# A change to a kernel

A Trainium2 kernel in raw Bass. Each change is traced through the code before it is run; then its result is given, and at the end why.

## The reference

~~~python
import numpy as np
import jax
import jax.numpy as jnp
def _softmax(x, axis=-1):
    return jax.nn.softmax(x, axis=axis)
def _gelu(x):
    return jax.nn.gelu(x, approximate=True)
def _silu(x):
    return jax.nn.silu(x)
def _sigmoid(x):
    return jax.nn.sigmoid(x)
def _layernorm(x, axis=-1, eps=1e-05):
    m = jnp.mean(x, axis=axis, keepdims=True)
    v = jnp.var(x, axis=axis, keepdims=True)
    return (x - m) / jnp.sqrt(v + eps)
def _scatter_add(tgt, idx, src, axis=0):
    return tgt.at[idx].add(src)
def _segment_sum(src, seg, n):
    return jax.ops.segment_sum(src, seg, n)
kernel_name = 'mk_prb_d1_jaxref_r4_4ef713'
def setup_inputs(seed: int=0):
    np.random.seed(seed)
    _w = jnp.asarray
    def _L0_attn_setup():
        import jax, jax.numpy as jnp
        import numpy as np
        H = 1024
        D = H // 4
        key = jax.random.key(seed)
        k1, k2, k3, k4, k5 = jax.random.split(key, 5)
        x = jax.random.normal(k1, (4, 1024, H), dtype=jnp.float32)
        s_in = 1.0 / np.sqrt(H)
        Wqkv = jax.random.normal(k2, (H, 3 * D), dtype=jnp.float32) * s_in
        bqkv = jax.random.normal(k3, (3 * D,), dtype=jnp.float32) * 0.01
        Wo = jax.random.normal(k4, (D, H), dtype=jnp.float32) * (1.0 / np.sqrt(D))
        bo = jax.random.normal(k5, (H,), dtype=jnp.float32) * 0.01
        return {'x': x, 'Wqkv': Wqkv, 'bqkv': bqkv, 'Wo': Wo, 'bo': bo}
    _L0_attn_in = _L0_attn_setup()
    def _L0_ffn_setup():
        import jax, jax.numpy as jnp
        import numpy as np
        HIDDEN = 1024
        INTER = 2752
        def _ternary_quantize(w):
            scale = jnp.mean(jnp.abs(w))
            return jnp.clip(jnp.round(w / scale), -1.0, 1.0) * scale
        key = jax.random.key(seed)
        kx, kg, ku, kd = jax.random.split(key, 4)
        x = jax.random.normal(kx, (2, 512, HIDDEN), dtype=jnp.float32)
        w_gate = _ternary_quantize(jax.random.normal(kg, (INTER, HIDDEN), dtype=jnp.float32) * 0.02)
        w_up = _ternary_quantize(jax.random.normal(ku, (INTER, HIDDEN), dtype=jnp.float32) * 0.02)
        w_down = _ternary_quantize(jax.random.normal(kd, (HIDDEN, INTER), dtype=jnp.float32) * 0.02)
        return {'x': x, 'w_gate': w_gate, 'w_up': w_up, 'w_down': w_down}
    _L0_ffn_in = _L0_ffn_setup()
    _d = {'L0_attn_x': _L0_attn_in['x'], 'L0_attn_Wqkv': _L0_attn_in['Wqkv'], 'L0_attn_bqkv': _L0_attn_in['bqkv'], 'L0_attn_Wo': _L0_attn_in['Wo'], 'L0_attn_bo': _L0_attn_in['bo'], 'L0_ffn_w_gate': _L0_ffn_in['w_gate'], 'L0_ffn_w_up': _L0_ffn_in['w_up'], 'L0_ffn_w_down': _L0_ffn_in['w_down']}
    _x0 = _d['L0_attn_x']
    _d['L0_attn_x'] = jax.random.normal(jax.random.fold_in(jax.random.key(seed), 1), (4, 512, 1024), dtype=_x0.dtype)
    del _x0
    return _d
def reference(L0_attn_x, L0_attn_Wqkv, L0_attn_bqkv, L0_attn_Wo, L0_attn_bo, L0_ffn_w_gate, L0_ffn_w_up, L0_ffn_w_down):
    def _L0_attn_ref(x, Wqkv, bqkv, Wo, bo):
        import jax, jax.numpy as jnp
        import numpy as np
        H = 1024
        D = H // 4
        B, S, C = x.shape
        d = C // 4
        qkv = jnp.einsum('bsc,cf->bsf', x, Wqkv) + bqkv
        qkv = qkv.reshape(B, S, 3, d)
        q, k, v = (qkv[:, :, 0], qkv[:, :, 1], qkv[:, :, 2])
        scale = 1.0 / jnp.sqrt(jnp.float32(d)).astype(x.dtype)
        attn = jnp.einsum('bqd,bkd->bqk', q, k) * scale
        attn = jax.nn.softmax(attn, axis=-1)
        out = jnp.einsum('bqk,bkd->bqd', attn, v)
        return jnp.einsum('bqd,dc->bqc', out, Wo) + bo
    def _L0_ffn_ref(x, w_gate, w_up, w_down):
        import jax, jax.numpy as jnp
        import numpy as np
        HIDDEN = 1024
        INTER = 2752
        def _ternary_quantize(w):
            scale = jnp.mean(jnp.abs(w))
            return jnp.clip(jnp.round(w / scale), -1.0, 1.0) * scale
        xf = x.astype(jnp.float32) / 128.0
        gate = jnp.einsum('bsh,ih->bsi', xf, w_gate)
        up = jnp.einsum('bsh,ih->bsi', xf, w_up)
        inter = jax.nn.silu(gate) * up
        inter_q = jnp.trunc(jnp.clip(inter * 128.0, -128.0, 127.0)).astype(jnp.int8)
        down = jnp.einsum('bsi,hi->bsh', inter_q.astype(jnp.float32), w_down)
        out = jnp.trunc(jnp.clip(down * 128.0, -128.0, 127.0)).astype(jnp.int8)
        return out
    x = L0_attn_x
    xn = _layernorm(x, axis=-1)
    x = x + _L0_attn_ref(xn, L0_attn_Wqkv, L0_attn_bqkv, L0_attn_Wo, L0_attn_bo) + _L0_ffn_ref(xn, L0_ffn_w_gate, L0_ffn_w_up, L0_ffn_w_down)
    return x
_drawn_inputs = setup_inputs
def setup_inputs(seed=0):
    import zlib
    import numpy as np
    out = dict(_drawn_inputs(seed))
    spreads = {}
    factors = {'L0_attn_bqkv': 5.074, 'L0_attn_bo': 5.771}
    for name, (base, spread) in spreads.items():
        noise = np.random.default_rng([zlib.crc32(name.encode()), seed]).standard_normal(out[name].shape)
        drawn = base * np.exp(spread * noise) if base else spread * noise
        out[name] = jnp.asarray(drawn.astype(out[name].dtype))
    for name, factor in factors.items():
        out[name] = (out[name] * factor).astype(out[name].dtype)
    return out
~~~

## The kernel

This version passes the check below. Parts that the changes do not touch are left out, as marked.

~~~python
from contextlib import ExitStack
import concourse.bass as bass
from concourse import mybir
ALU = mybir.AluOpType
ACT = mybir.ActivationFunctionType
F32 = mybir.dt.float32
F16 = mybir.dt.float16
AX_X = mybir.AxisListType.X
ABSMAX = bass.bass_isa.ReduceOp.absmax
P = 128
W_UNIT = 8192.0
X_UNIT = 1024.0
ROUND = 2.0 ** 23
TINY = 1e-30
EPS = 1e-5
ACT_Q = 128.0
def build(nc, x_tok, x_feat, w_qkv, b_qk, b_v, w_gu, w_gu_last, w_down, w_o, b_o, out):
    TOK, H = x_tok.shape
    KT = H // P
    CH = 512
    B = TOK // CH
    TT = CH // P
    NF = w_qkv.shape[1]
    DT = NF // 3
    D = DT * P
    NI = w_gu.shape[0]
    HALF = P // 2
    IT = NI + 1
    HT = H // P
    SOFT = float(D) ** -0.5
    GU = KT * P
    DN = IT * P
    with ExitStack() as ctx:
        def sb(name, shape, dt):
            return ctx.enter_context(nc.sbuf_tensor(name, shape, dt))
        def sem(name):
            return ctx.enter_context(nc.semaphore(name))
        xn = sb("xn", [P, B, 2, KT, CH], F16)
        act_q = sb("act_q", [P, IT, TOK], F16)
        attn_t = sb("attn_t", [P, DT, TOK], F32)
        gu_in = sb("gu_in", [P, 2, GU], F32)
        gu_hi = sb("gu_hi", [P, 2, 2, KT, P], F16)
        gu_lo = sb("gu_lo", [P, 2, 2, KT, P], F16)
        sig = sb("sig", [P, 2, CH], F32)
        mag = sb("mag", [P, 2, CH], F32)
        sgn = sb("sgn", [P, 2, CH], F16)
        rnd = sb("rnd", [P, CH], F32)
        tmp = sb("tmp", [P, CH], F32)
# ... lines 49 to 57 left out
        to_unit_n = sb("to_unit_n", [P, 2, 2], F32)
        unit = sb("unit", [P, 2, 2], F32)
        descale = sb("descale", [P, 2, 2], F32)
        stats = sb("stats", [P, TT, 2, 6], F32)
        mean_var = sb("mean_var", [P, TT, 2], F32)
        std = sb("std", [P, TT], F32)
        rstd = sb("rstd", [P, TT], F32)
# ... lines 65 to 73 left out
        def in_a(n):
            place[0] += n
            assert place[0] <= IT * TOK // 2
            return a32[:, place[0] - n:place[0]]
# ... lines 78 to 87 left out
        def in_xn(b):
            return xn[:, b, :, :, :].rearrange("p a k s -> p (a k s)")
        dn_in = in_xn(0).bitcast(F32)[:, 0:DN]
        wo_in = in_xn(0).bitcast(F32)[:, DN:DN + 2 * DT * P].rearrange("p (b d c) -> p b d c", b=2, d=DT)
        dn_hi = [in_xn(1 + i)[:, 0:DN].rearrange("p (i c) -> p i c", i=IT) for i in range(2)]
        dn_lo = [in_xn(1 + i)[:, DN:2 * DN].rearrange("p (i c) -> p i c", i=IT) for i in range(2)]
# ... lines 94 to 96 left out
        ps = ctx.enter_context(nc.psum_tensor("ps", [P, 8, CH], F32))
# ... lines 98 to 101 left out
        wo_in_ok = [sem(f"wo_in_ok{i}") for i in range(2)]
        xf_in_ok = [sem(f"xf_in_ok{i}") for i in range(2)]
        stored = [sem(f"stored{i}") for i in range(2)]
        wmax_ok, gmax_ok, wtop_ok, winv_ok, scales_ok = (
            sem("wmax_ok"), sem("gmax_ok"), sem("wtop_ok"), sem("winv_ok"), sem("scales_ok"))
        whi_ok, werr_ok, wlo_ok = sem("whi_ok"), sem("werr_ok"), sem("wlo_ok")
        stats_ok, mv_ok, std_ok, rstd_ok, rstd_x_ok, norm_ok = (
            sem("stats_ok"), sem("mv_ok"), sem("std_ok"), sem("rstd_ok"), sem("rstd_x_ok"), sem("norm_ok"))
        xt_ready, xhi_ok, xlo_ok = sem("xt_ready"), sem("xhi_ok"), sem("xlo_ok")
        qk_ready, qk_ok, v_ready, v_ok = sem("qk_ready"), sem("qk_ok"), sem("v_ready"), sem("v_ok")
        s_ready, max_ok, bias_ok, exp_ok = sem("s_ready"), sem("max_ok"), sem("bias_ok"), sem("exp_ok")
        inv_ok, prob_ok, pt_ready, pt_ok = sem("inv_ok"), sem("prob_ok"), sem("pt_ready"), sem("pt_ok")
        pv_ready, attn_ok = sem("pv_ready"), sem("attn_ok")
        gu_ready, silu_ok, inter_ok, mag_ok, sgn_ok = (
            sem("gu_ready"), sem("silu_ok"), sem("inter_ok"), sem("mag_ok"), sem("sgn_ok"))
        rnd_ok, over_ok, floor_ok, signed_ok, q_ok = (
            sem("rnd_ok"), sem("over_ok"), sem("floor_ok"), sem("signed_ok"), sem("q_ok"))
        dn_ready, res_ok, out_ok, bo_ok = sem("dn_ready"), sem("res_ok"), sem("out_ok"), sem("bo_ok")
        JOBS_B = IT * B
        QKV_B = 1
        DN_B = 1 + IT
        def parts(blk):
            return 2 * blk + (NF - 2)
        block = ctx.enter_context(nc.Block())
        @block.sync
        def _(sp):
            def load_x(b):
                for half in range(2):
                    sp.dma_start(x_in[:, 2 * half:2 * half + 2, :],
                                 x_tok[bass.ds(b * CH + half * 2 * P, 2 * P), :].rearrange("(t p) h -> p t h", p=P)
                                 ).then_inc(x_in_ok[half], 16)
            load_x(0)
            sp.dma_start(wqkv_in, w_qkv.rearrange("p f n -> p (f n)")).then_inc(wqkv_in_ok, 16)
            sp.dma_start(bqk[:, :], b_qk).then_inc(small_in, 16)
            sp.dma_start(bo[:, :], b_o).then_inc(small_in, 16)
            sp.dma_start(bv, b_v.partition_broadcast(P)).then_inc(small_in, 16)
            sp.dma_start(gu_in[:, :, :], w_gu[0]).then_inc(gu_in_ok, 16)
            with sp.Fori(1, B) as b:
                sp.wait_ge(xt_ready, b * TT)
                load_x(b)
            with sp.Fori(1, NI) as t:
                sp.wait_ge(wlo_ok, parts(t + QKV_B))
                sp.dma_start(gu_in[:, :, :], w_gu[bass.ds(t, 1)].rearrange("a p g n -> p (a g) n")).then_inc(gu_in_ok, 16)
            sp.wait_ge(wlo_ok, parts(NI + QKV_B))
            sp.dma_start(gu_in[:, 0, :], w_gu_last).then_inc(gu_in_ok, 16)
            sp.wait_ge(gu_ready, NI * B + 1)
            sp.dma_start(dn_in, w_down[0]).then_inc(dn_in_ok, 16)
            sp.dma_start(wo_in[:, 0, :, :], w_o[0]).then_inc(wo_in_ok[0], 16)
            sp.wait_ge(gu_ready, NI * B + B)
            sp.dma_start(xf_in[0], x_feat[0]).then_inc(xf_in_ok[0], 16)
            def load_down(h, par):
                sp.wait_ge(wlo_ok, parts(h + DN_B))
                sp.dma_start(dn_in, w_down[bass.ds(h, 1)].rearrange("a p n -> p (a n)")).then_inc(dn_in_ok, 16)
                sp.dma_start(wo_in[:, par, :, :],
                             w_o[bass.ds(h, 1)].rearrange("a p d c -> p (a d) c")).then_inc(wo_in_ok[par], 16)
                sp.dma_start(xf_in[par], x_feat[bass.ds(h, 1)].rearrange("a p n -> p (a n)")).then_inc(xf_in_ok[par], 16)
            def store(h, par):
                for c in range(B):
                    sp.wait_ge(out_ok, B * h + (c + 1))
                    sp.dma_start(out[bass.ds(h, 1)].rearrange("a p n -> p (a n)")[:, c * CH:(c + 1) * CH],
                                 out_sb[par][:, c * CH:(c + 1) * CH]).then_inc(stored[par], 16)
            load_down(1, 1)
            store(0, 0)
            with sp.Fori(0, (HT - 1 - 1) // 2) as pair:
                h = pair * 2 + 1
                load_down(h + 1, 0)
                store(h, 1)
                load_down(h + 2, 1)
                store(h + 1, 0)
            store(HT - 1, 1)
            for par in range(2):
                sp.wait_ge(stored[par], 16 * B * HT // 2)
        @block.gpsimd
        def _(pool):
            nc.gpsimd.memset(ident[:, :], 0.0).then_inc(ident0, 1)
            nc.gpsimd.memset(eps[:, :], EPS).then_inc(eps_ok, 1)
            pool.wait_ge(ident0, 1)
            nc.gpsimd.affine_select(out=ident[:, :], in_=ident[:, :], compare_op=ALU.not_equal, fill=1.0,
                                    base=0, pattern=[[-1, P]], channel_multiplier=1).then_inc(ident_ok, 1)
            for n in range(1 + IT + HT):
                pool.wait_ge(wmax_ok, n + 1)
                nc.gpsimd.partition_all_reduce(gmax[:, :], wmax[:, :], P, ABSMAX).then_inc(gmax_ok, 1)
        @block.tensor
        def _(pe):
            def xpart(b, part, k, lo, n):
                if isinstance(b, int):
                    return xn[:, b, part, k, lo:lo + n]
                return xn[:, bass.ds(b, 1), part, k, lo:lo + n].rearrange("p a s -> p (a s)")
            def transposes(b, after=True):
                for t in range(TT):
                    pe.wait_ge(norm_ok, b * TT + (t + 1))
                    if t >= 2:
                        pe.wait_ge(xhi_ok, b * TT + (t - 1))
                        pe.wait_ge(xlo_ok, b * TT + (t - 1))
                    for k in range(KT):
                        mm = nc.tensor.transpose(ps[:, 2 * (t % 2) + k // 4, (k % 4) * P:(k % 4 + 1) * P],
                                                 x_in[:, t, k * P:(k + 1) * P], ident[:, :])
                    mm.then_inc(xt_ready, 1)
# ... lines 200 to 223 left out
            def scores(b):
                pe.wait_ge(qk_ok, b * 4 + 4)
                for t in range(TT):
                    for d in range(DT):
                        mm = nc.tensor.matmul(ps[:, 4 + t, :], q_t[:, d, t * P:(t + 1) * P], k_t[:, d, :],
                                              start=(d == 0), stop=(d == DT - 1))
                    mm.then_inc(s_ready, 1)
            def attend(b):
                for t in range(TT):
                    pe.wait_ge(prob_ok, b * TT + (t + 1))
                    for j in range(TT):
                        mm = nc.tensor.transpose(ps[:, 4 + t, j * P:(j + 1) * P],
                                                 prob[:, t, j * P:(j + 1) * P], ident[:, :])
                    mm.then_inc(pt_ready, 1)
                pe.wait_ge(pt_ok, b * TT + TT)
                pe.wait_ge(v_ok, b * TT + TT)
                for d in range(DT):
                    for j in range(TT):
                        mm = nc.tensor.matmul(ps[:, d, :], v[:, j, d * P:(d + 1) * P], prob_t[:, j, :],
                                              start=(j == 0), stop=(j == TT - 1))
                    mm.then_inc(pv_ready, 1)
            pe.wait_ge(ident_ok, 1)
            transposes(0)
            pe.wait_ge(wlo_ok, NF)
            queries_keys(0)
            pe.wait_ge(qk_ok, 4)
            values(0)
            with pe.Fori(0, B - 1) as b:
                scores(b)
                pe.wait_ge(v_ok, b * TT + TT)
                transposes(b + 1)
                queries_keys(b + 1)
                pe.wait_ge(qk_ok, b * 4 + 8)
                attend(b)
                values(b + 1)
                pe.wait_ge(attn_ok, b * DT + DT)
            scores(B - 1)
            attend(B - 1)
            def gate_up(t, par, first=False):
                pe.wait_ge(wlo_ok, parts(t + (QKV_B + 1)))
                for c in range(B):
                    if not first:
                        pe.wait_ge(inter_ok, B * t + (c + 1 - B))
                    for g in range(2):
                        for k in range(KT):
                            nc.tensor.matmul(ps[:, 2 * c + g, :], gu_hi[:, par, g, k, :], xn[:, c, 0, k, :],
                                             start=(k == 0), stop=False)
                            nc.tensor.matmul(ps[:, 2 * c + g, :], gu_hi[:, par, g, k, :], xn[:, c, 1, k, :],
                                             start=False, stop=False)
                            mm = nc.tensor.matmul(ps[:, 2 * c + g, :], gu_lo[:, par, g, k, :], xn[:, c, 0, k, :],
                                                  start=False, stop=(k == KT - 1))
                    mm.then_inc(gu_ready, 1)
            pe.wait_ge(attn_ok, B * DT)
            gate_up(0, 0, first=True)
            with pe.Fori(0, (NI - 1) // 2) as pair:
                t = pair * 2 + 1
                gate_up(t, 1)
                gate_up(t + 1, 0)
            pe.wait_ge(wlo_ok, parts(IT + QKV_B))
            for c in range(B):
                pe.wait_ge(inter_ok, B * NI + (c + 1 - B))
                for k in range(KT):
                    nc.tensor.matmul(ps[:, 2 * c, :], gu_hi[:, 1, 0, k, :], xn[:, c, 0, k, :],
                                     start=(k == 0), stop=False)
                    nc.tensor.matmul(ps[:, 2 * c, :], gu_hi[:, 1, 0, k, :], xn[:, c, 1, k, :],
                                     start=False, stop=False)
                    mm = nc.tensor.matmul(ps[:, 2 * c, :], gu_lo[:, 1, 0, k, :], xn[:, c, 0, k, :],
                                          start=False, stop=(k == KT - 1))
                mm.then_inc(gu_ready, 1)
            def down(h, par, first=False):
                pe.wait_ge(wlo_ok, parts(h + (DN_B + 1)))
                for c in range(B):
                    if first:
                        pe.wait_ge(inter_ok, B * NI + (c + 1))
                    else:
                        pe.wait_ge(res_ok, B * h + (c + 1 - B))
                        pe.wait_ge(sgn_ok, B * h + (JOBS_B + c + 1 - B))
                    if first:
                        pe.wait_ge(q_ok, B * NI + (c + 1))
                    for i in range(IT):
                        n = P if i < NI else HALF
                        nc.tensor.matmul(ps[:, 2 * c, :], dn_hi[par][0:n, i, :], act_q[0:n, i, c * CH:(c + 1) * CH],
                                         start=(i == 0), stop=False)
                        nc.tensor.matmul(ps[:, 2 * c, :], dn_lo[par][0:n, i, :], act_q[0:n, i, c * CH:(c + 1) * CH],
                                         start=False, stop=(i == IT - 1))
                    if c == 0:
                        pe.wait_ge(wo_in_ok[par], wo_count[0])
                    for d in range(DT):
                        mm = nc.tensor.matmul(ps[:, 2 * c + 1, :], wo_in[:, par, d, :],
                                              attn_t[:, d, c * CH:(c + 1) * CH],
                                              start=(d == 0), stop=(d == DT - 1))
                    mm.then_inc(dn_ready, 1)
            wo_count = [16]
            down(0, 0, first=True)
            with pe.Fori(0, (HT - 1 - 1) // 2) as pair:
                h = pair * 2 + 1
                wo_count[0] = 8 * h + 8
                down(h, 1)
                wo_count[0] = 8 * h + 24
                down(h + 1, 0)
            wo_count[0] = 16 * HT // 2
            down(HT - 1, 1)
        @block.vector
        def _(dve):
            def block_max(blk, src, loaded, count):
                dve.wait_ge(loaded, count)
                nc.vector.tensor_reduce(wmax[:, :], src, AX_X, ALU.max, apply_absolute_value=True).then_inc(wmax_ok, 1)
            def block_scales(blk, par, one, to_value0, to_value1):
                dve.wait_ge(gmax_ok, blk + 1)
# ... lines 333 to 347 left out
            def part_error(done, hi, scale, w):
                dve.wait_ge(whi_ok, done)
                nc.vector.scalar_tensor_tensor(w, hi, scale, w, ALU.mult, ALU.subtract).then_inc(werr_ok, 1)
            GU_VALUE = 1.0 / (W_UNIT * X_UNIT * ACT_Q)
            DN_VALUE = ACT_Q / W_UNIT
            def gu_errors(t, par):
                for g in range(2):
                    part_error(parts(t + QKV_B) + (g + 1),
                               gu_hi[:, par, g, :, :].rearrange("p k c -> p (k c)"),
                               unit[:, par, g:g + 1], gu_in[:, g, :])
            def gu_last_views(g):
                return (gu_hi[:, 1, 0, :, g * HALF:(g + 1) * HALF],
                        gu_in[:, 0, g * GU // 2:(g + 1) * GU // 2].rearrange("p (k c) -> p k c", k=KT))
# ... lines 361 to 380 left out
            def x_low(b):
                for t in range(TT):
                    dve.wait_ge(xhi_ok, b * TT + (t + 1))
                    src = ps[:, 2 * (t % 2):2 * (t % 2) + 2, :].rearrange("p a (k s) -> p (a k) s", s=P)
                    dst = xn[:, bass.ds(b, 1), :, :, t * P:(t + 1) * P].rearrange("p a l k s -> p (a l) k s")
                    nc.vector.tensor_tensor(dst[:, 1], src, dst[:, 0], ALU.subtract).then_inc(xlo_ok, 1)
# ... lines 387 to 427 left out
            def quantise(j, buf, dst):
                n = dst.shape[0]
                dve.wait_ge(mag_ok, j + 1)
                nc.vector.tensor_scalar(rnd[0:n], mag[0:n, buf, :], ROUND, None, ALU.add).then_inc(rnd_ok, 1)
                dve.wait_ge(rnd_ok, j + 1)
                nc.vector.scalar_tensor_tensor(tmp[0:n], rnd[0:n], ROUND, mag[0:n, buf, :],
                                               ALU.subtract, ALU.is_gt).then_inc(over_ok, 1)
                dve.wait_ge(over_ok, j + 1)
                nc.vector.scalar_tensor_tensor(rnd[0:n], rnd[0:n], ROUND, tmp[0:n],
                                               ALU.subtract, ALU.subtract).then_inc(floor_ok, 1)
                dve.wait_ge(floor_ok, j + 1)
                dve.wait_ge(sgn_ok, j + 1)
                nc.vector.tensor_tensor(tmp[0:n], rnd[0:n], sgn[0:n, buf, :], ALU.mult).then_inc(signed_ok, 1)
                dve.wait_ge(signed_ok, j + 1)
                nc.vector.tensor_scalar(dst, tmp[0:n], 127.0, -128.0, ALU.min, ALU.max).then_inc(q_ok, 1)
            def job_b(t, par, c):
                buf = c % 2
                j = B * t + c
                dve.wait_ge(silu_ok, j + 1)
                nc.vector.scalar_tensor_tensor(sig[:, buf, :], ps[:, 2 * c + 1, :], descale[:, par, 1:2],
                                               sig[:, buf, :], ALU.mult, ALU.mult).then_inc(inter_ok, 1)
                dst = act_q[:, bass.ds(t, 1), c * CH:(c + 1) * CH].rearrange("p a s -> p (a s)")
                quantise(j, buf, dst)
            def tile_b(t, par, last=False):
                if not last:
                    block_max(t + (QKV_B + 1), gu_in[:, :, :], gu_in_ok, 16 * t + 32)
                job_b(t, par, 0)
                block_scales(t + (QKV_B + 1), 1 - par, False, GU_VALUE, GU_VALUE * ACT_Q)
                gu_errors(t + 1, 1 - par)
                for c in range(1, B):
                    job_b(t, par, c)
# ... lines 459 to 472 left out
            def dn_max(h, count):
                block_max(h + DN_B, dn_in.rearrange("p (g n) -> p g n", g=2), dn_in_ok, count)
# ... lines 475 to 480 left out
            for c in range(B):
# ... lines 482 to 486 left out
                if c == 0:
                    dn_max(0, 16)
                    block_scales(DN_B, 0, True, DN_VALUE, DN_VALUE)
                    dve.wait_ge(gu_ready, B * NI + 2)
                if c == 1:
                    dn_errors(0, 0)
            def job_c(h, par, c):
                buf = c % 2
                j = B * h + (JOBS_B + c)
                res = out_sb[par][:, c * CH:(c + 1) * CH]
                dve.wait_ge(dn_ready, B * h + (c + 1))
                nc.vector.scalar_tensor_tensor(res, ps[:, 2 * c + 1, :], bo_now[:, par:par + 1],
                                               xf_in[par][:, c * CH:(c + 1) * CH], ALU.add, ALU.add).then_inc(res_ok, 1)
                quantise(j, buf, tmp[:, :])
                dve.wait_ge(q_ok, j + 1)
                dve.wait_ge(res_ok, B * h + (c + 1))
                nc.vector.tensor_tensor(res, res, tmp[:, :], ALU.add).then_inc(out_ok, 1)
            def tile_c(h, par, loads, first=False, last=False):
                if not first:
                    pass
                nc.vector.tensor_copy(bo_now[:, par:par + 1], bo[:, bass.ds(h, 1)]).then_inc(bo_ok, 1)
                dve.wait_ge(bo_ok, h + 1)
                dve.wait_ge(xf_in_ok[par], loads)
                if not last:
                    dn_max(h + 1, 16 * h + 32)
                if first is False:
                    dve.wait_ge(stored[par], store_count[0])
                job_c(h, par, 0)
                if not last:
                    block_scales(h + (DN_B + 1), 1 - par, True, DN_VALUE, DN_VALUE)
                    dn_errors(h + 1, 1 - par)
                for c in range(1, B):
                    job_c(h, par, c)
# ... lines 520 to 531 left out
        def _(act):
            def std_devs(b):
                act.wait_ge(mv_ok, b + 1)
                nc.scalar.activation(std[:, :], mean_var[:, :, 1], ACT.Sqrt, bias=eps[:, 0:1]).then_inc(std_ok, 1)
            def x_high(b):
                for t in range(TT):
                    act.wait_ge(xt_ready, b * TT + (t + 1))
                    src = ps[:, 2 * (t % 2):2 * (t % 2) + 2, :].rearrange("p a (k s) -> p (a k) s", s=P)
                    dst = xn[:, bass.ds(b, 1), :, :, t * P:(t + 1) * P].rearrange("p a l k s -> p (a l) k s")
                    nc.scalar.activation(dst[:, 0], src, ACT.Copy).then_inc(xhi_ok, 1)
            def high(w, scale, hi):
                nc.scalar.activation(hi, w, ACT.Copy, scale=scale).then_inc(whi_ok, 1)
            def low(done, err, scale, lo):
                act.wait_ge(werr_ok, done)
                nc.scalar.activation(lo, err, ACT.Copy, scale=scale).then_inc(wlo_ok, 1)
            def flat(a, n):
                return a.rearrange("p k c -> p (k c)")
            def copy_qk(b):
                for f in range(2 * DT):
                    act.wait_ge(qk_ready, b * 4 + (f + 1))
                    dst = (q_t if f < DT else k_t)[:, f % DT, :]
                    g = f // (NF // 2)
                    nc.scalar.activation(dst, ps[:, f, :], ACT.Identity, bias=bqk[:, f:f + 1],
                                         scale=descale[:, 1, g:g + 1]).then_inc(qk_ok, 1)
            def exps(b):
                act.wait_ge(bias_ok, b + 1)
                for t in range(TT):
                    nc.scalar.activation(prob[:, t, :], ps[:, 4 + t, :], ACT.Exp, bias=soft_bias[:, t:t + 1],
                                         scale=SOFT, accum_out=row_sum[:, t:t + 1]).then_inc(exp_ok, 1)
            def copy_prob_t(b):
                for t in range(TT):
                    act.wait_ge(pt_ready, b * TT + (t + 1))
                    nc.scalar.activation(prob_t[:, :, t * P:(t + 1) * P],
                                         ps[:, 4 + t, :].rearrange("p (j s) -> p j s", s=P),
                                         ACT.Copy).then_inc(pt_ok, 1)
            def copy_attn(b):
                for d in range(DT):
                    act.wait_ge(pv_ready, b * DT + (d + 1))
                    nc.scalar.activation(attn_t[:, d, bass.ds(b * CH, CH)], ps[:, d, :], ACT.Copy).then_inc(attn_ok, 1)
            def gu_high(t, par):
                act.wait_ge(scales_ok, t + (QKV_B + 1))
                for g in range(2):
                    high(gu_in[:, g, :], to_unit[:, par, g:g + 1], flat(gu_hi[:, par, g, :, :], 0))
            def gu_low(t, par):
                for g in range(2):
                    low(parts(t + QKV_B) + (g + 1), gu_in[:, g, :], to_unit_n[:, par, g:g + 1],
                        flat(gu_lo[:, par, g, :, :], 0))
            act.wait_ge(eps_ok, 1)
            std_devs(0)
            x_high(0)
            act.wait_ge(scales_ok, 1)
            for f in range(NF):
                g = f // (NF // 2)
# ... lines 585 to 599 left out
            copy_prob_t(B - 1)
            gu_low(0, 0)
            copy_attn(B - 1)
            def magnitude_sign(j, buf, n, src, scale):
                nonfirst = not (isinstance(j, int) and j < 2)
                if nonfirst:
                    act.wait_ge(over_ok, j - 1)
                nc.scalar.activation(mag[0:n, buf, :], src, ACT.Abs, scale=scale).then_inc(mag_ok, 1)
                if nonfirst:
                    act.wait_ge(signed_ok, j - 1)
                nc.scalar.activation(sgn[0:n, buf, :], src, ACT.Sign, scale=scale).then_inc(sgn_ok, 1)
            def job_b(t, par, c):
                buf, j = c % 2, B * t + c
                act.wait_ge(gu_ready, j + 1)
                nc.scalar.activation(sig[:, buf, :], ps[:, 2 * c, :], ACT.Silu,
                                     scale=descale[:, par, 0:1]).then_inc(silu_ok, 1)
                act.wait_ge(inter_ok, j + 1)
                magnitude_sign(j, buf, P, sig[:, buf, :], 1.0)
            def tile_b(t, par):
                job_b(t, par, 0)
                gu_high(t + 1, 1 - par)
                gu_low(t + 1, 1 - par)
                for c in range(1, B):
                    job_b(t, par, c)
# ... lines 624 to 630 left out
            def last_views(g, parts_of):
                return (gu_in[:, 0, g * GU // 2:(g + 1) * GU // 2].rearrange("p (k c) -> p k c", k=KT),
                        parts_of[:, 1, 0, :, g * HALF:(g + 1) * HALF])
            act.wait_ge(scales_ok, NI + QKV_B + 1)
            for g in range(2):
                w, hi = last_views(g, gu_hi)
                high(w, to_unit[:, 1, g:g + 1], hi)
            for g in range(2):
                w, lo = last_views(g, gu_lo)
                low(parts(NI + QKV_B) + (g + 1), w, to_unit_n[:, 1, g:g + 1], lo)
            for c in range(1, B):
                job_b(NI - 1, 0, c)
            def dn_views(par, g, dst):
                n = DN // 2
                return (dn_in[:, g * n:(g + 1) * n], dst[par].rearrange("p i c -> p (i c)")[:, g * n:(g + 1) * n])
            def dn_high(h, par):
                act.wait_ge(scales_ok, h + (DN_B + 1))
                for g in range(2):
                    w, hi = dn_views(par, g, dn_hi)
                    high(w, to_unit[:, par, 0:1], hi)
            def dn_low(h, par):
                for g in range(2):
                    w, lo = dn_views(par, g, dn_lo)
                    low(parts(h + DN_B) + (g + 1), w, to_unit_n[:, par, 0:1], lo)
            for c in range(B):
                buf, j = c % 2, B * NI + c
                act.wait_ge(gu_ready, j + 1)
                nc.scalar.activation(sig[0:HALF, buf, :], ps[0:HALF, 2 * c, :], ACT.Silu,
                                     scale=descale[0:HALF, 1, 0:1])
                act.wait_ge(over_ok, j - 1)
                nc.scalar.activation(mag[0:HALF, buf, :], ps[HALF:P, 2 * c, :], ACT.Copy,
                                     scale=descale[HALF:P, 1, 1:2]).then_inc(silu_ok, 1)
                act.wait_ge(inter_ok, j + 1)
                magnitude_sign(j, buf, HALF, sig[0:HALF, buf, :], 1.0)
                if c == 1:
                    dn_high(0, 0)
                if c == 2:
                    dn_low(0, 0)
            def job_c(h, par, c):
                buf = c % 2
                j = B * h + (JOBS_B + c)
                act.wait_ge(dn_ready, B * h + (c + 1))
                magnitude_sign(j, buf, P, ps[:, 2 * c, :], descale[:, par, 0:1])
            def tile_c(h, par, last=False):
                job_c(h, par, 0)
                if not last:
                    dn_high(h + 1, 1 - par)
                    dn_low(h + 1, 1 - par)
                for c in range(1, B):
                    job_c(h, par, c)
# ... lines 681 to 686 left out
def kernel(L0_attn_x, L0_attn_Wqkv, L0_attn_bqkv, L0_attn_Wo, L0_attn_bo, L0_ffn_w_gate, L0_ffn_w_up, L0_ffn_w_down):
# ... lines 688 to 699 left out
    def tiles(w, n):
        return w.reshape(-1, n, kt, P).transpose(0, 3, 2, 1)
    gate, up, down = (np.asarray(w) for w in (L0_ffn_w_gate, L0_ffn_w_up, L0_ffn_w_down))
# ... lines 703 to 722 left out
    args = [nc.dram_tensor(k, a.shape, mybir.dt.from_np(a.dtype), kind="ExternalInput").ap() for k, a in arrays.items()]
    out = nc.dram_tensor("out", (kt, P, batch * seq), F32, kind="ExternalOutput").ap()
# ... lines 725 to 728 left out
~~~

## The check

Each version is built for the chip and then run in the instruction-level simulator with its race detector on. The run must end, and the outputs must be finite and agree with the reference within bounds. A version can fail by a data race, a semaphore race, a deadlock, NaN or inf, wrong values, a read of memory that it has not written, or a refusal by the build. The simulator fills memory that was never written with NaN and refuses most reads of bytes that still belong to an earlier tile.

## Change 1, to the kernel above

~~~diff
--- before.py
+++ after.py
@@ -5,12 +5,16 @@
 ACT = mybir.ActivationFunctionType
 F32 = mybir.dt.float32
 F16 = mybir.dt.float16
+I32 = mybir.dt.int32
 AX_X = mybir.AxisListType.X
 ABSMAX = bass.bass_isa.ReduceOp.absmax
 P = 128
 W_UNIT = 8192.0
 X_UNIT = 1024.0
-ROUND = 2.0 ** 23
+HALVES_UP = 2.0 ** 22 - 0.25
+HALVES_DOWN = 2.0 ** 22 - 0.75
+ONES_UP = 2.0 ** 23
+ONES_DOWN = 2.0 ** 23 + 1
 TINY = 1e-30
 EPS = 1e-5
 ACT_Q = 128.0
@@ -58,6 +62,9 @@
         to_unit_n = sb("to_unit_n", [P, 2, 2], F32)
         unit = sb("unit", [P, 2, 2], F32)
         descale = sb("descale", [P, 2, 2], F32)
+        lo_sum = sb("lo_sum", [P, 2, 2], F32)
+        lo_top = sb("lo_top", [P, 2], F32)
+        has_lo = sb("has_lo", [P, 2], F32)
         stats = sb("stats", [P, TT, 2, 6], F32)
         mean_var = sb("mean_var", [P, TT, 2], F32)
         std = sb("std", [P, TT], F32)
@@ -105,6 +112,7 @@
         wmax_ok, gmax_ok, wtop_ok, winv_ok, scales_ok = (
             sem("wmax_ok"), sem("gmax_ok"), sem("wtop_ok"), sem("winv_ok"), sem("scales_ok"))
         whi_ok, werr_ok, wlo_ok = sem("whi_ok"), sem("werr_ok"), sem("wlo_ok")
+        lo_sum_ok, lo_top_ok, has_lo_ok = sem("lo_sum_ok"), sem("lo_top_ok"), sem("has_lo_ok")
         stats_ok, mv_ok, std_ok, rstd_ok, rstd_x_ok, norm_ok = (
             sem("stats_ok"), sem("mv_ok"), sem("std_ok"), sem("rstd_ok"), sem("rstd_x_ok"), sem("norm_ok"))
         xt_ready, xhi_ok, xlo_ok = sem("xt_ready"), sem("xhi_ok"), sem("xlo_ok")
@@ -114,8 +122,7 @@
         pv_ready, attn_ok = sem("pv_ready"), sem("attn_ok")
         gu_ready, silu_ok, inter_ok, mag_ok, sgn_ok = (
             sem("gu_ready"), sem("silu_ok"), sem("inter_ok"), sem("mag_ok"), sem("sgn_ok"))
-        rnd_ok, over_ok, floor_ok, signed_ok, q_ok = (
-            sem("rnd_ok"), sem("over_ok"), sem("floor_ok"), sem("signed_ok"), sem("q_ok"))
+        rnd_ok, floor_ok, signed_ok, q_ok = sem("rnd_ok"), sem("floor_ok"), sem("signed_ok"), sem("q_ok")
         dn_ready, res_ok, out_ok, bo_ok = sem("dn_ready"), sem("res_ok"), sem("out_ok"), sem("bo_ok")
         JOBS_B = IT * B
         QKV_B = 1
@@ -140,9 +147,9 @@
                 sp.wait_ge(xt_ready, b * TT)
                 load_x(b)
             with sp.Fori(1, NI) as t:
-                sp.wait_ge(wlo_ok, parts(t + QKV_B))
+                sp.wait_ge(lo_sum_ok, 2 * t)
                 sp.dma_start(gu_in[:, :, :], w_gu[bass.ds(t, 1)].rearrange("a p g n -> p (a g) n")).then_inc(gu_in_ok, 16)
-            sp.wait_ge(wlo_ok, parts(NI + QKV_B))
+            sp.wait_ge(lo_sum_ok, 2 * NI)
             sp.dma_start(gu_in[:, 0, :], w_gu_last).then_inc(gu_in_ok, 16)
             sp.wait_ge(gu_ready, NI * B + 1)
             sp.dma_start(dn_in, w_down[0]).then_inc(dn_in_ok, 16)
@@ -150,7 +157,7 @@
             sp.wait_ge(gu_ready, NI * B + B)
             sp.dma_start(xf_in[0], x_feat[0]).then_inc(xf_in_ok[0], 16)
             def load_down(h, par):
-                sp.wait_ge(wlo_ok, parts(h + DN_B))
+                sp.wait_ge(lo_sum_ok, 2 * h + 2 * IT)
                 sp.dma_start(dn_in, w_down[bass.ds(h, 1)].rearrange("a p n -> p (a n)")).then_inc(dn_in_ok, 16)
                 sp.dma_start(wo_in[:, par, :, :],
                              w_o[bass.ds(h, 1)].rearrange("a p d c -> p (a d) c")).then_inc(wo_in_ok[par], 16)
@@ -181,6 +188,13 @@
             for n in range(1 + IT + HT):
                 pool.wait_ge(wmax_ok, n + 1)
                 nc.gpsimd.partition_all_reduce(gmax[:, :], wmax[:, :], P, ABSMAX).then_inc(gmax_ok, 1)
+                if n >= QKV_B:
+                    m, par = n - QKV_B, (n - QKV_B) % 2
+                    pool.wait_ge(lo_sum_ok, 2 * m + 2)
+                    nc.gpsimd.partition_all_reduce(lo_top[:, :], lo_sum[:, par, :], P, ABSMAX).then_inc(lo_top_ok, 1)
+                    pool.wait_ge(lo_top_ok, m + 1)
+                    nc.gpsimd.tensor_tensor(has_lo[:, par:par + 1], lo_top[:, 0:1], lo_top[:, 1:2],
+                                            ALU.add).then_inc(has_lo_ok, 1)
         @block.tensor
         def _(pe):
             def xpart(b, part, k, lo, n):
@@ -242,6 +256,7 @@
                         mm = nc.tensor.matmul(ps[:, d, :], v[:, j, d * P:(d + 1) * P], prob_t[:, j, :],
                                               start=(j == 0), stop=(j == TT - 1))
                     mm.then_inc(pv_ready, 1)
+            low_reg = pe.alloc_register("low_parts")
             pe.wait_ge(ident_ok, 1)
             transposes(0)
             pe.wait_ge(wlo_ok, NF)
@@ -259,70 +274,79 @@
                 pe.wait_ge(attn_ok, b * DT + DT)
             scores(B - 1)
             attend(B - 1)
+            def parts_made(n):
+                pe.wait_ge(wlo_ok, parts(n + (QKV_B + 1)))
+                pe.wait_ge(has_lo_ok, n + 1)
+            def by_low_parts(par, body):
+                pe.reg_load(low_reg, has_lo[0:1, par:par + 1].bitcast(I32))
+                with pe.If_ne(low_reg, 0):
+                    body(True)
+                with pe.Else():
+                    body(False)
+            def gate_up_job(dst, par, g, c, low, following=None):
+                for k in range(KT):
+                    nc.tensor.matmul(dst, gu_hi[:, par, g, k, :], xn[:, c, 0, k, :], start=(k == 0), stop=False)
+                    if low:
+                        nc.tensor.matmul(dst, gu_lo[:, par, g, k, :], xn[:, c, 0, k, :], start=False, stop=False)
+                    if k == KT - 1 and following is not None:
+                        parts_made(following)
+                    mm = nc.tensor.matmul(dst, gu_hi[:, par, g, k, :], xn[:, c, 1, k, :],
+                                          start=False, stop=(k == KT - 1))
+                return mm
             def gate_up(t, par, first=False):
-                pe.wait_ge(wlo_ok, parts(t + (QKV_B + 1)))
-                for c in range(B):
-                    if not first:
-                        pe.wait_ge(inter_ok, B * t + (c + 1 - B))
-                    for g in range(2):
-                        for k in range(KT):
-                            nc.tensor.matmul(ps[:, 2 * c + g, :], gu_hi[:, par, g, k, :], xn[:, c, 0, k, :],
-                                             start=(k == 0), stop=False)
-                            nc.tensor.matmul(ps[:, 2 * c + g, :], gu_hi[:, par, g, k, :], xn[:, c, 1, k, :],
-                                             start=False, stop=False)
-                            mm = nc.tensor.matmul(ps[:, 2 * c + g, :], gu_lo[:, par, g, k, :], xn[:, c, 0, k, :],
-                                                  start=False, stop=(k == KT - 1))
-                    mm.then_inc(gu_ready, 1)
+                def jobs(low):
+                    for c in range(B):
+                        if not first:
+                            pe.wait_ge(inter_ok, B * t + (c + 1 - B))
+                        gate_up_job(ps[:, 2 * c, :], par, 0, c, low)
+                        gate_up_job(ps[:, 2 * c + 1, :], par, 1, c, low,
+                                    t + 1 if c == B - 1 else None).then_inc(gu_ready, 1)
+                by_low_parts(par, jobs)
             pe.wait_ge(attn_ok, B * DT)
+            parts_made(0)
             gate_up(0, 0, first=True)
             with pe.Fori(0, (NI - 1) // 2) as pair:
                 t = pair * 2 + 1
                 gate_up(t, 1)
                 gate_up(t + 1, 0)
-            pe.wait_ge(wlo_ok, parts(IT + QKV_B))
-            for c in range(B):
-                pe.wait_ge(inter_ok, B * NI + (c + 1 - B))
-                for k in range(KT):
-                    nc.tensor.matmul(ps[:, 2 * c, :], gu_hi[:, 1, 0, k, :], xn[:, c, 0, k, :],
-                                     start=(k == 0), stop=False)
-                    nc.tensor.matmul(ps[:, 2 * c, :], gu_hi[:, 1, 0, k, :], xn[:, c, 1, k, :],
-                                     start=False, stop=False)
-                    mm = nc.tensor.matmul(ps[:, 2 * c, :], gu_lo[:, 1, 0, k, :], xn[:, c, 0, k, :],
-                                          start=False, stop=(k == KT - 1))
-                mm.then_inc(gu_ready, 1)
-            def down(h, par, first=False):
-                pe.wait_ge(wlo_ok, parts(h + (DN_B + 1)))
+            def last_jobs(low):
                 for c in range(B):
-                    if first:
-                        pe.wait_ge(inter_ok, B * NI + (c + 1))
-                    else:
-                        pe.wait_ge(res_ok, B * h + (c + 1 - B))
-                        pe.wait_ge(sgn_ok, B * h + (JOBS_B + c + 1 - B))
-                    if first:
-                        pe.wait_ge(q_ok, B * NI + (c + 1))
-                    for i in range(IT):
-                        n = P if i < NI else HALF
-                        nc.tensor.matmul(ps[:, 2 * c, :], dn_hi[par][0:n, i, :], act_q[0:n, i, c * CH:(c + 1) * CH],
-                                         start=(i == 0), stop=False)
-                        nc.tensor.matmul(ps[:, 2 * c, :], dn_lo[par][0:n, i, :], act_q[0:n, i, c * CH:(c + 1) * CH],
-                                         start=False, stop=(i == IT - 1))
-                    if c == 0:
-                        pe.wait_ge(wo_in_ok[par], wo_count[0])
-                    for d in range(DT):
-                        mm = nc.tensor.matmul(ps[:, 2 * c + 1, :], wo_in[:, par, d, :],
-                                              attn_t[:, d, c * CH:(c + 1) * CH],
-                                              start=(d == 0), stop=(d == DT - 1))
-                    mm.then_inc(dn_ready, 1)
-            wo_count = [16]
-            down(0, 0, first=True)
-            with pe.Fori(0, (HT - 1 - 1) // 2) as pair:
+                    pe.wait_ge(inter_ok, B * NI + (c + 1 - B))
+                    gate_up_job(ps[:, 2 * c, :], 1, 0, c, low,
+                                IT if c == B - 1 else None).then_inc(gu_ready, 1)
+            by_low_parts(1, last_jobs)
+            def down(h, par, wo_loads, first=False, last=False):
+                def jobs(low):
+                    for c in range(B):
+                        dst = ps[:, 2 * c, :]
+                        if first:
+                            pe.wait_ge(q_ok, B * NI + (c + 1))
+                        else:
+                            pe.wait_ge(res_ok, B * h + (c + 1 - B))
+                            pe.wait_ge(sgn_ok, B * h + (JOBS_B + c + 1 - B))
+                        for i in range(IT):
+                            n = P if i < NI else HALF
+                            q = act_q[0:n, i, c * CH:(c + 1) * CH]
+                            nc.tensor.matmul(dst, dn_hi[par][0:n, i, :], q,
+                                             start=(i == 0), stop=(i == IT - 1 and not low))
+                            if low:
+                                nc.tensor.matmul(dst, dn_lo[par][0:n, i, :], q, start=False, stop=(i == IT - 1))
+                        if c == 0:
+                            pe.wait_ge(wo_in_ok[par], wo_loads)
+                        for d in range(DT):
+                            if c == B - 1 and d == DT - 1 and not last:
+                                parts_made(h + (IT + 1))
+                            mm = nc.tensor.matmul(ps[:, 2 * c + 1, :], wo_in[:, par, d, :],
+                                                  attn_t[:, d, c * CH:(c + 1) * CH],
+                                                  start=(d == 0), stop=(d == DT - 1))
+                        mm.then_inc(dn_ready, 1)
+                by_low_parts(par, jobs)
+            down(0, 0, 16, first=True)
+            with pe.Fori(0, (HT - 2) // 2) as pair:
                 h = pair * 2 + 1
-                wo_count[0] = 8 * h + 8
-                down(h, 1)
-                wo_count[0] = 8 * h + 24
-                down(h + 1, 0)
-            wo_count[0] = 16 * HT // 2
-            down(HT - 1, 1)
+                down(h, 1, 16 * pair + 16)
+                down(h + 1, 0, 16 * pair + 32)
+            down(HT - 1, 1, 16 * HT // 2, last=True)
         @block.vector
         def _(dve):
             def block_max(blk, src, loaded, count):
@@ -428,18 +452,16 @@
             def quantise(j, buf, dst):
                 n = dst.shape[0]
                 dve.wait_ge(mag_ok, j + 1)
-                nc.vector.tensor_scalar(rnd[0:n], mag[0:n, buf, :], ROUND, None, ALU.add).then_inc(rnd_ok, 1)
+                nc.vector.tensor_scalar(rnd[0:n], mag[0:n, buf, :], HALVES_UP, HALVES_DOWN,
+                                        ALU.add, ALU.subtract).then_inc(rnd_ok, 1)
                 dve.wait_ge(rnd_ok, j + 1)
-                nc.vector.scalar_tensor_tensor(tmp[0:n], rnd[0:n], ROUND, mag[0:n, buf, :],
-                                               ALU.subtract, ALU.is_gt).then_inc(over_ok, 1)
-                dve.wait_ge(over_ok, j + 1)
-                nc.vector.scalar_tensor_tensor(rnd[0:n], rnd[0:n], ROUND, tmp[0:n],
-                                               ALU.subtract, ALU.subtract).then_inc(floor_ok, 1)
+                nc.vector.tensor_scalar(tmp[0:n], rnd[0:n], ONES_UP, ONES_DOWN,
+                                        ALU.add, ALU.subtract).then_inc(floor_ok, 1)
                 dve.wait_ge(floor_ok, j + 1)
                 dve.wait_ge(sgn_ok, j + 1)
-                nc.vector.tensor_tensor(tmp[0:n], rnd[0:n], sgn[0:n, buf, :], ALU.mult).then_inc(signed_ok, 1)
+                nc.vector.tensor_tensor(sgn[0:n, buf, :], tmp[0:n], sgn[0:n, buf, :], ALU.mult).then_inc(signed_ok, 1)
                 dve.wait_ge(signed_ok, j + 1)
-                nc.vector.tensor_scalar(dst, tmp[0:n], 127.0, -128.0, ALU.min, ALU.max).then_inc(q_ok, 1)
+                nc.vector.tensor_scalar(dst, sgn[0:n, buf, :], 127.0, -128.0, ALU.min, ALU.max).then_inc(q_ok, 1)
             def job_b(t, par, c):
                 buf = c % 2
                 j = B * t + c
@@ -497,10 +519,10 @@
                 dve.wait_ge(dn_ready, B * h + (c + 1))
                 nc.vector.scalar_tensor_tensor(res, ps[:, 2 * c + 1, :], bo_now[:, par:par + 1],
                                                xf_in[par][:, c * CH:(c + 1) * CH], ALU.add, ALU.add).then_inc(res_ok, 1)
-                quantise(j, buf, tmp[:, :])
+                quantise(j, buf, sgn[:, buf, :])
                 dve.wait_ge(q_ok, j + 1)
                 dve.wait_ge(res_ok, B * h + (c + 1))
-                nc.vector.tensor_tensor(res, res, tmp[:, :], ALU.add).then_inc(out_ok, 1)
+                nc.vector.tensor_tensor(res, res, sgn[:, buf, :], ALU.add).then_inc(out_ok, 1)
             def tile_c(h, par, loads, first=False, last=False):
                 if not first:
                     pass
@@ -541,9 +563,11 @@
                     nc.scalar.activation(dst[:, 0], src, ACT.Copy).then_inc(xhi_ok, 1)
             def high(w, scale, hi):
                 nc.scalar.activation(hi, w, ACT.Copy, scale=scale).then_inc(whi_ok, 1)
-            def low(done, err, scale, lo):
+            def low(done, err, scale, lo, total=None):
                 act.wait_ge(werr_ok, done)
                 nc.scalar.activation(lo, err, ACT.Copy, scale=scale).then_inc(wlo_ok, 1)
+                if total is not None:
+                    nc.scalar.activation(err, err, ACT.Abs, scale=scale, accum_out=total).then_inc(lo_sum_ok, 1)
             def flat(a, n):
                 return a.rearrange("p k c -> p (k c)")
             def copy_qk(b):
@@ -575,7 +599,7 @@
             def gu_low(t, par):
                 for g in range(2):
                     low(parts(t + QKV_B) + (g + 1), gu_in[:, g, :], to_unit_n[:, par, g:g + 1],
-                        flat(gu_lo[:, par, g, :, :], 0))
+                        flat(gu_lo[:, par, g, :, :], 0), lo_sum[:, par, g:g + 1])
             act.wait_ge(eps_ok, 1)
             std_devs(0)
             x_high(0)
@@ -600,13 +624,13 @@
             copy_prob_t(B - 1)
             gu_low(0, 0)
             copy_attn(B - 1)
-            def magnitude_sign(j, buf, n, src, scale):
+            def magnitude_sign(j, buf, n, src, scale, used, count):
                 nonfirst = not (isinstance(j, int) and j < 2)
                 if nonfirst:
-                    act.wait_ge(over_ok, j - 1)
+                    act.wait_ge(rnd_ok, j - 1)
                 nc.scalar.activation(mag[0:n, buf, :], src, ACT.Abs, scale=scale).then_inc(mag_ok, 1)
                 if nonfirst:
-                    act.wait_ge(signed_ok, j - 1)
+                    act.wait_ge(used, count)
                 nc.scalar.activation(sgn[0:n, buf, :], src, ACT.Sign, scale=scale).then_inc(sgn_ok, 1)
             def job_b(t, par, c):
                 buf, j = c % 2, B * t + c
@@ -614,7 +638,7 @@
                 nc.scalar.activation(sig[:, buf, :], ps[:, 2 * c, :], ACT.Silu,
                                      scale=descale[:, par, 0:1]).then_inc(silu_ok, 1)
                 act.wait_ge(inter_ok, j + 1)
-                magnitude_sign(j, buf, P, sig[:, buf, :], 1.0)
+                magnitude_sign(j, buf, P, sig[:, buf, :], 1.0, q_ok, j - 1)
             def tile_b(t, par):
                 job_b(t, par, 0)
                 gu_high(t + 1, 1 - par)
@@ -637,7 +661,7 @@
                 high(w, to_unit[:, 1, g:g + 1], hi)
             for g in range(2):
                 w, lo = last_views(g, gu_lo)
-                low(parts(NI + QKV_B) + (g + 1), w, to_unit_n[:, 1, g:g + 1], lo)
+                low(parts(NI + QKV_B) + (g + 1), w, to_unit_n[:, 1, g:g + 1], lo, lo_sum[:, 1, g:g + 1])
             for c in range(1, B):
                 job_b(NI - 1, 0, c)
             def dn_views(par, g, dst):
@@ -651,17 +675,17 @@
             def dn_low(h, par):
                 for g in range(2):
                     w, lo = dn_views(par, g, dn_lo)
-                    low(parts(h + DN_B) + (g + 1), w, to_unit_n[:, par, 0:1], lo)
+                    low(parts(h + DN_B) + (g + 1), w, to_unit_n[:, par, 0:1], lo, lo_sum[:, par, g:g + 1])
             for c in range(B):
                 buf, j = c % 2, B * NI + c
                 act.wait_ge(gu_ready, j + 1)
                 nc.scalar.activation(sig[0:HALF, buf, :], ps[0:HALF, 2 * c, :], ACT.Silu,
                                      scale=descale[0:HALF, 1, 0:1])
-                act.wait_ge(over_ok, j - 1)
+                act.wait_ge(rnd_ok, j - 1)
                 nc.scalar.activation(mag[0:HALF, buf, :], ps[HALF:P, 2 * c, :], ACT.Copy,
                                      scale=descale[HALF:P, 1, 1:2]).then_inc(silu_ok, 1)
                 act.wait_ge(inter_ok, j + 1)
-                magnitude_sign(j, buf, HALF, sig[0:HALF, buf, :], 1.0)
+                magnitude_sign(j, buf, HALF, sig[0:HALF, buf, :], 1.0, q_ok, j - 1)
                 if c == 1:
                     dn_high(0, 0)
                 if c == 2:
@@ -670,7 +694,11 @@
                 buf = c % 2
                 j = B * h + (JOBS_B + c)
                 act.wait_ge(dn_ready, B * h + (c + 1))
-                magnitude_sign(j, buf, P, ps[:, 2 * c, :], descale[:, par, 0:1])
+                if isinstance(h, int) and B * h + c < 2:
+                    used, count = q_ok, JOBS_B + c - 1
+                else:
+                    used, count = out_ok, B * h + (c - 1)
+                magnitude_sign(j, buf, P, ps[:, 2 * c, :], descale[:, par, 0:1], used, count)
             def tile_c(h, par, last=False):
                 job_c(h, par, 0)
                 if not last:
~~~

### Trace

1. The hunks, in order.
- Constants: `ROUND` goes; `HALVES_UP`, `HALVES_DOWN`, `ONES_UP`, `ONES_DOWN` and `I32` come.
- Buffers `lo_sum`, `lo_top`, `has_lo` and three semaphores are added; `over_ok` goes.
- SP waits for reloads move from `wlo_ok` to `lo_sum_ok`.
- Pool: per weight block after the first, an all-reduce of `lo_sum` into `lo_top` and an add into `has_lo`.
- PE: a register load of `has_lo`, an If/Else around each tile, low-part matmuls only if needed, and `parts_made` before the last matmul of each tile but the last.
- DVE: `quantise` becomes two double adds, and its later steps use `sgn` in place.
- ACT: `low` gains an in-place Abs with `accum_out`; `magnitude_sign` waits on `rnd_ok` and `q_ok`/`out_ok`.
- Partly left out: block_scales, dn_errors, kernel and others.

2. SP counts. INTER = 2752 gives NI = 21, IT = 22, and B = 4. `parts(t + QKV_B)` was NF + 2t, meaning two low parts for each of blocks 0..t-1; `lo_sum_ok, 2 * t` means the same, one instruction later. For down, `2 * h + 2 * IT` covers blocks 0..h+21, the old meaning. Trips t = 1 (2), t = 20 (40), last (42) and h = 7 (58) agree. The Abs, the last accessor of `gu_in`/`dn_in`, increments `lo_sum_ok`, so a reload follows it.

3. Does `activation(err, err, ACT.Abs, ...)` overwrite err before the preceding `lo` has read it? Both are on ScalarE, which the Trainium skill's PSUM page gives as a strict FIFO. Each element is read before its own write. Nobody reads err later. Likely closed, though no wait stands between the two.

4. Reuse of `lo_sum[:, par]`. Block m+2 is written by ACT after `scales_ok`, which rests on `gmax_ok` for m+2. Pool issues that reduce only after `pool.wait_ge(lo_top_ok, m + 1)`, so block m has been read. Parity: the last gate block is m = 21, par 1; down h is m = 22 + h, par h % 2. Both match ACT.

5. Can the all-reduce of m+1 overwrite `lo_top` while some Q7 core still does the add of m? The GPSIMD page warns that Pool program order does not order its cores. Here the reduce waits `lo_sum_ok` for m+1; ACT makes that after `gu_ready` (or `dn_ready`) of tile m, and PE reached that tile after `has_lo_ok, m + 1`. The chain orders them. `has_lo[:, par]` is rewritten for m+2 only after tile m+1's first job, later than PE's load for m. The add reads `lo_top` behind its own wait.

6. Deadlock from `parts_made(t + 1)` inside tile t? It stands before the last matmul of chunk 3. ACT's `tile_b(t)` needs only `gu_ready` 4t+1 before `gu_high(t + 1)` and `gu_low`; DVE makes block t+1's scales after job 4t; Pool's earlier `lo_sum_ok` wait is already met. For t = 0: chunk 0 signals 1, then parts 1 are made while PE runs chunks 1..3. For the last gate tile, `dn_low(0, 0)` runs at c == 2, before chunk 3's `gu_ready` is needed. For down, `dn_low(h + 1)` follows chunk 0. No cycle.

7. Removed waits. `down(first)` loses `inter_ok` but keeps `q_ok, B * NI + (c + 1)`; q follows `mag_ok`, which follows `inter_ok` on ACT. `wo_loads` for h = 1 is 16 and for h = 2 is 32, equal to 8h+8 and 8(h-1)+24. PSUM groups: start on the first matmul, stop on the last in both branches. Skipping low parts only when the sum of magnitudes is zero loses nothing.

8. `mag` and `sgn`. The only quantise reader of `mag` is now the first tensor_scalar, so `rnd_ok, j - 1` covers job j-2. `sgn` is read last by q (job_b) or by the output add (job_c); `q_ok, j - 1` and `out_ok, B * h + (c - 1)` each cover job j-2, and the first two down jobs use `q_ok, JOBS_B + c - 1`. Each DVE step waits on its producer. fp16 holds integers to 2048 exactly, and larger values clip at 127 or -128.

9. Does the new floor give floor(m)? VectorE computes in fp32.
- 2^22 - 0.25 = 4194303.75 and 2^22 - 0.75 = 4194303.25 are exact, with spacing 0.25 below 2^22 and 0.5 above.
- m = 5: sum 2^22 + 4.75, a tie, goes to 2^22 + 5; r = 5.75; r + 2^23 rounds to 2^23 + 6; less 2^23 + 1 gives 5. Right.
- m = 5.9: sum rounds to 2^22 + 5.5, r = 6.25, then 2^23 + 6, giving 5. Right.
- m = 0.3: sum rounds to 2^22, r = 0.75, then 2^23 + 1, giving 0. Right.
- m = 0.001: the sum 4194303.751 is below 2^22 and rounds to 4194303.75; r = 0.5; 2^23 + 0.5 is a tie and goes to the even 2^23; less 2^23 + 1 gives **-1**.
So each m below 0.125 gives -1. At m = 0 the sign of 0 hides it; otherwise the quantised value is minus the sign. If the pairs kept extra precision instead, r would be m + 0.5, and for m < 0.5 the second pair would give a negative value, m - 0.5.

10. Do such m occur? Ternary weights have scale about 0.016 and about 69% nonzero; xn is about unit size and divided by 128. Gate and up have a spread near sqrt(1024 × 0.69) × 0.016 / 128 = 0.0033. Then 128 × silu(gate) × up is about 0.0007. Practically all m are below 0.125, so the reference holds inter_q = 0 and an FFN term of 0.

11. The old steps gave 0: rnd - 2^23 = 0, not greater than m, floor 0. Now act_q is ±1 almost everywhere. Down sums 2752 such terms with spread about sqrt(2752 × 0.69) × 0.016 = 0.7; times 128 that is about 90, clipped at 127. The output gains errors of tens on values of a few units. All stay finite.

12. Forecast. The ordering places examined close: `lo_top` reuse by the ready chain, the branch loads by `has_lo_ok`. Legality of the register load and branch is not decided by the printed lines and leaves a small chance of a refusal. The wrong floor for m < 0.125 occurs on every schedule and for nearly every element, so finite wrong values are expected.

Verdict before the run: it gives wrong values (chance of passing: 4 in 100).

### Result

The version gave wrong values.

~~~text
output 0 (4, 512, 1024): relative error 7.631e+01 (under 2e-2 is asked for); farthest at (3, 358, 838): -127.36239624023438 for 0.6376147270202637
~~~

## Trying a fix

Step 9 found it: for m below 0.125, `r + ONES_UP` is the tie 2^23 + 0.5, giving -1. Step 11's clipped FFN errors match -127.36 against 0.6376 and relative error 76.31. The second pair must send that tie upward and keep every other floor.

~~~diff
--- before.py
+++ after.py
@@ -14,6 +14,6 @@
 HALVES_UP = 2.0 ** 22 - 0.25
 HALVES_DOWN = 2.0 ** 22 - 0.75
-ONES_UP = 2.0 ** 23
-ONES_DOWN = 2.0 ** 23 + 1
+ONES_UP = 2.0 ** 23 + 1
+ONES_DOWN = 2.0 ** 23 + 2
 TINY = 1e-30
 EPS = 1e-5
~~~

With r = 0.5 the sum is 2^23 + 1.5, whose tie goes to the even 2^23 + 2, giving 0. For every other m, r is n + 0.75 or n + 1.25, so the sum rounds to 2^23 + n + 2 and gives n. Both constants are exact in fp32. The size of the printed error fits -1 values, hence rounding after each step. Counts and buffers stay; a second value fault hidden by the first is the small remaining risk. Chance of passing: 95 in 100.

The patched version passed the check.

The run confirms that the two shifted constants give values within the bound, with the double adds, the branch and the new semaphores kept; the patched version was not run on a chip. The patch cures the fault and gives up nothing. The try's "For every other m" holds only while m is below about 2^22; larger values reach the clip anyway. Both stages call the one `quantise`, so no other place needs mending.

## Why change 1 failed

The rule is fp32 spacing and round-to-even: just below 2^22 fp32 steps by 0.25, so the leftover half survives the first pair and meets a tie in the second. It follows from the printed constants; the Trainium skill's VectorE page states fp32 compute. The original kernel instead corrected its rounding with `ALU.is_gt`. A chip would likely be harmed too, since its VectorE also computes in fp32 (not run).

The trace in hindsight. The forecast was right. Step 9 decided it with m = 0.001, and steps 10 and 11 carried it to the output. Recounted, these hold. Step 11 names only the upper clip; the printed miss lies at the lower one. Steps 4 and 6 lean on `block_scales`, partly left out. The patched version keeps the register load, the branch and the new semaphores, so the doubt in step 12 about a refusal is settled for the build, and the ordering of steps 2 to 8 raised no complaint in the simulator.

To carry over. When a floor is rewritten as additions of large fp32 constants, evaluate it near zero as well as at integers: a sum that stays just below a power of two has a finer spacing, and its leftover half can tie the wrong way.
